# A change to a kernel

A Trainium2 kernel in Tile for eight cores. Each change is traced through the code before it is run; then its result is given, and at the end why.

## The inputs

From the reference program:

~~~python
kernel_name = 'mk_xattn_seq_d2_seqx_r4_763e9c'
~~~

The reference program's inputs, by name, type and shape, before any split over the cores:

~~~text
x: bfloat16 [4, 1024, 256]
ctx_1024: bfloat16 [4, 154, 256]
L0_xattn_Wq: bfloat16 [256, 256]
L0_xattn_Wk: bfloat16 [256, 256]
L0_xattn_Wv: bfloat16 [256, 256]
L1_xattn_W_Q: bfloat16 [256, 1024]
L1_xattn_W_K: bfloat16 [256, 1024]
L1_xattn_W_V: bfloat16 [256, 1024]
L1_xattn_W_O: bfloat16 [1024, 256]
L1_xattn_ln_gamma: bfloat16 [256]
L1_xattn_ln_beta: bfloat16 [256]
~~~

## The kernel

This version passes the check below.

~~~python
import ml_dtypes
import numpy as np
import concourse.bass as bass
from concourse import mybir
from concourse.masks import make_identity
from concourse.libnrt import PhysicalAddress, get_dma_mask_from_physical
from concourse.replica_groups import logical_to_physical_core_id
BF = mybir.dt.bfloat16
F32 = mybir.dt.float32
ACTF = mybir.ActivationFunctionType
ALU = mybir.AluOpType
AX = mybir.AxisListType
GROUP = [list(range(8))]
S = 154
NT = 4
ORDER = (2, 0, 1, 3)
R_HIGH = 1e25
R_LOW = 1e-25
def input_shard_spec():
    return {
        "x": (("core_a", "core_b"), "hbm", None),
        "ctx_1024": (("core_a", "core_b"), None, None),
    }
def _tables():
    k = np.arange(128)[:, None]
    q = np.arange(128)[None, :]
    tri = (q >= k).astype(np.float32)
    kt = (np.arange(128) % 32)[:, None]
    m = np.ones((2, 128, 3, 128), np.float32)
    m[0, :, 0] = tri
    m[0, :, 1] = 0.0
    m[0, :, 2] = (q >= kt).astype(np.float32)
    add = np.zeros((2, 128, 2, S), np.float32)
    rows = np.arange(128)[:, None]
    for t in range(2):
        add[0, :, t] = np.where(np.arange(S)[None, :] > 128 * t + rows, -1e9, 0.0)
    return m.astype(ml_dtypes.bfloat16), add
def kernel(tc, ins, outs):
    nc = tc.nc
    out = outs[0][:, :, :].flatten_outer_dims()
    x = ins["x"][:, :, :].flatten_outer_dims()
    ctx = ins["ctx_1024"][:, :, :].flatten_outer_dims()
    mnp, addnp = _tables()
    add_d = nc.inline_tensor(addnp, name="add_table")
    mask_d = nc.inline_tensor(mnp, name="mask_table")
    with (
        tc.sbuf_pool(name="const", bufs=1) as cp,
        tc.sbuf_pool(name="work", bufs=2) as wp,
        tc.psum_pool(name="ps", bufs=2) as pp,
    ):
        recv = cp.tile([128, NT, 7, 256], BF, name="recv")
        flags = cp.tile([128, 8, 16 * NT], BF, name="flags")
        recv2 = cp.tile([128, 8, NT * 256], BF, name="recv2")
        cc_cm = tc.collective(replica_groups=GROUP, shared_outs=[recv[:], flags[:], recv2[:]], sems=NT + 2)
        cc = cc_cm.__enter__()
        def ps(shape, dtype, tag):
            return pp.tile(shape, dtype, tag=tag, bufs={"mm": 2, "sc": 3, "acc": 2, "o": 1}[tag], name=tag)
        def load_w(eng, name, kt, cols):
            t = cp.tile([128, kt, cols], BF, name="w_" + name)
            eng.dma_start(t[:], ins[name][:, :].rearrange("(k p) c -> p k c", p=128))
            return t
        ident = cp.tile([128, 128], BF, name="ident")
        make_identity(nc, ident[:])
        fill = cp.tile([128, 512], BF, name="fill")
        nc.vector.memset(fill[:], 0.0)
        ctxs = cp.tile([77, 2, 256], BF, name="ctxs")
        nc.sync.dma_start(ctxs[:], ctx.rearrange("(a p) d -> p a d", p=77))
        wk0 = load_w(nc.scalar, "L0_xattn_Wk", 2, 256)
        wq0 = load_w(nc.sync, "L0_xattn_Wq", 2, 256)
        xs = cp.tile([128, NT, 256], BF, name="xs")
        nc.scalar.dma_start(xs[:], x.rearrange("(t p) d -> p t d", p=128))
        wv0 = load_w(nc.scalar, "L0_xattn_Wv", 2, 256)
        wK = load_w(nc.sync, "L1_xattn_W_K", 2, 1024)
        wQ = load_w(nc.sync, "L1_xattn_W_Q", 2, 1024)
        wV = load_w(nc.sync, "L1_xattn_W_V", 2, 1024)
        wO = load_w(nc.sync, "L1_xattn_W_O", 8, 256)
        pid = nc.gpsimd.partition_id()
        mask = cp.tile([128, 3, 128], BF, name="mask")
        nc.gpsimd.dma_start(
            mask[:],
            mask_d[bass.ds(pid % 2, 1), :, :, :].rearrange("o p a b -> (o p) a b"),
        )
        gam = cp.tile([128, 256], BF, name="gam")
        bet = cp.tile([128, 256], BF, name="bet")
        nc.sync.dma_start(gam[:], ins["L1_xattn_ln_gamma"][:].unsqueeze(0).to_broadcast([128, 256]))
        nc.sync.dma_start(bet[:], ins["L1_xattn_ln_beta"][:].unsqueeze(0).to_broadcast([128, 256]))
        nc.scalar.preload_act_table_set("natural_log_exp_and_others")
        eps = cp.tile([128, 1], F32, name="eps")
        nc.gpsimd.memset(eps[:], 1e-5)
        A = [cp.tile([128, 256], BF, name=f"A{i}") for i in range(NT)]
        for a in A:
            nc.gpsimd.memset(a[:, S:256], 0.0)
        v0b = cp.tile([128, 256], BF, name="v0b")
        nc.gpsimd.memset(v0b[:], 0.0)
        KTt = cp.tile([128, 8, 128], BF, name="KTt")
        nc.gpsimd.memset(KTt[:], 0.0)
        V = cp.tile([128, 16, 65], BF, name="V")
        nc.gpsimd.memset(V[:, :, 64:65], 1.0)
        Vt = cp.tile([128, 4, 4, 65], BF, name="Vt")
        nc.gpsimd.memset(Vt[:], 0.0)
        for j in range(4):
            nc.gpsimd.memset(Vt[32 * j : 32 * j + 26, :, j, 64:65], 1.0)
        ms = tc.manual_schedule(
            engines={mybir.EngineType.PE, mybir.EngineType.Activation, mybir.EngineType.DVE}
        )
        ms.__enter__()
        def keep_warm(n, tag):
            w = ps([128, 512], F32, tag)
            for _ in range(n):
                nc.tensor.matmul(w[:], fill[:, 0:128], fill[:], start=True, stop=True, skip_group_check=True)
        keep_warm(4, "o")
        ctxT = cp.tile([128, 2, S], BF, name="ctxT")
        tp = ps([128, 2, 2, 128], BF, "mm")
        for kt in range(2):
            for a in range(2):
                nc.tensor.transpose(
                    tp[:, kt, a, 0:77], ctxs[:, a, kt * 128 : (kt + 1) * 128], ident[0:77, 0:77]
                )
        nc.vector.tensor_copy(ctxT[:].rearrange("p k (a c) -> p k a c", a=2), tp[:, :, :, 0:77])
        keep_warm(1, "o")
        k0T = cp.tile([128, 2, S], BF, name="k0T")
        p = ps([128, 2, S], F32, "mm")
        for dt in range(2):
            for kt in range(2):
                nc.tensor.matmul(
                    p[:, dt, :], wk0[:, kt, dt * 128 : (dt + 1) * 128], ctxT[:, kt, :], start=kt == 0, stop=kt == 1
                )
        nc.scalar.copy(k0T[:], p[:])
        wq0T = cp.tile([128, 2, 256], BF, name="wq0T")
        keep_warm(1, "o")
        tp = ps([128, 2, 256], BF, "acc")
        for dt in range(2):
            for kt in range(2):
                nc.tensor.transpose(
                    tp[:, dt, kt * 128 : (kt + 1) * 128], wq0[:, kt, dt * 128 : (dt + 1) * 128], ident[:]
                )
        nc.vector.tensor_copy(wq0T[:], tp[:])
        xT = [cp.tile([128, 2, 256], BF, name=f"xT{i}") for i in range(2)]
        def xpose(i):
            tp = ps([128, 2, 256], BF, "acc")
            for kt in range(2):
                for tt in range(2):
                    nc.tensor.transpose(
                        tp[:, kt, tt * 128 : tt * 128 + 128], xs[:, ORDER[2 * i + tt], kt * 128 : (kt + 1) * 128],
                        ident[:],
                    )
            nc.vector.tensor_copy(xT[i][:], tp[:])
        xpose(0)
        M = cp.tile([128, 2, S], BF, name="M")
        p = ps([128, 2, S], F32, "mm")
        for kt in range(2):
            for dt in range(2):
                nc.tensor.matmul(
                    p[:, kt, :], wq0T[:, dt, kt * 128 : (kt + 1) * 128], k0T[:, dt, :], start=dt == 0, stop=dt == 1
                )
        nc.scalar.mul(M[:], p[:], 1.0 / 16.0)
        s0s, nmaxs, x1T, ATs = {}, {}, {}, {}
        for i in range(2):
            x1T[i] = cp.tile([128, 2, 256], BF, name=f"x1T{i}")
        def xin(i):
            return xT[i // 2][:, :, (i % 2) * 128 : (i % 2) * 128 + 128]
        def l0_score(i, tag):
            s0s[i] = s0 = ps([128, S], F32, tag)
            for kt in range(2):
                nc.tensor.matmul(s0[:], xin(i)[:, kt, :], M[:, kt, :], start=kt == 0, stop=kt == 1)
        def l0_max(i):
            nmaxs[i] = cp.tile([128, 1], F32, name=f"nmax{i}")
            nc.vector.tensor_reduce(nmaxs[i][:], s0s[i][:], AX.X, ALU.max, negate=True)
        dsums = {}
        def l0_exp(i):
            dsums[i] = cp.tile([128, 1], F32, name=f"dsum{i}")
            nc.scalar.activation(
                A[i][:, 0:S], s0s[i][:], ACTF.Exp, bias=nmaxs[i][:], accum_out=dsums[i][:]
            )
        def l0_norm(i):
            nc.vector.reciprocal(dsums[i][:], dsums[i][:])
            nc.vector.tensor_scalar_mul(A[i][:, 0:S], A[i][:, 0:S], dsums[i][:])
        def l0_trans(i):
            tp = ps([128, 2, 128], BF, "acc")
            for kk in range(2):
                nc.tensor.transpose(tp[:, kk, :], A[i][:, kk * 128 : kk * 128 + 128], ident[:])
            AT = ATs[i] = wp.tile([128, 2, 128], BF, name="AT")
            nc.vector.tensor_copy(AT[:], tp[:])
        def l0_out(i):
            AT = ATs[i]
            p = ps([128, 2, 128], F32, "acc")
            for dt in range(2):
                ds_ = slice(dt * 128, (dt + 1) * 128)
                nc.tensor.matmul(p[:, dt, :], v0a[:, ds_], AT[:, 0, :], start=True, stop=False)
                nc.tensor.matmul(p[:, dt, :], v0b[:, ds_], AT[:, 1, :], start=False, stop=True)
            nc.vector.tensor_tensor(xq(i), p[:], xin(i), ALU.add)
        KT = cp.tile([128, 8, S], BF, name="KT")
        def keys(lo, n):
            p = ps([128, 3, S], F32, "sc")
            for mi in range(n):
                m = lo + mi
                for kt in range(2):
                    nc.tensor.matmul(
                        p[:, mi, :], wK[:, kt, m * 128 : (m + 1) * 128], ctxT[:, kt, :], start=kt == 0, stop=kt == 1
                    )
            nc.scalar.copy(KT[:, lo : lo + n, :], p[:, 0:n, :])
        def key_tails():
            for half in range(2):
                for mm in range(2):
                    j = 2 * mm + half
                    r = slice(64 * half, 64 * half + 64)
                    nc.gpsimd.tensor_copy(
                        KTt[r, :, :].rearrange("p (g a) c -> p g a c", a=2)[:, :, mm, 32 * j : 32 * j + 26],
                        KT[r, :, :].rearrange("p (g a) c -> p g a c", a=2)[:, :, mm, 128:S],
                    )
        def value_tails():
            p = ps([128, 256], F32, "sc")
            for kt in range(2):
                for j in range(4):
                    nc.tensor.matmul(
                        p[32 * j : 32 * j + 26, :],
                        ctxT[:, kt, 128:S],
                        wV[:, kt, :].rearrange("p (g j d) -> p j g d", g=4, j=4)[:, j, :, :],
                        start=kt == 0, stop=kt == 1, skip_group_check=True,
                    )
            for j in range(4):
                r = slice(32 * j, 32 * j + 26)
                eng = nc.vector.tensor_copy if j < 2 else nc.scalar.copy
                eng(Vt[r, :, j, 0:64], p[r, :].rearrange("p (g d) -> p g d", g=4))
        def values(nh):
            p = ps([128, 512], F32, "sc")
            for kt in range(2):
                nc.tensor.matmul(
                    p[:], ctxT[:, kt, 0:128], wV[:, kt, nh * 512 : (nh + 1) * 512], start=kt == 0, stop=kt == 1
                )
            (nc.vector.tensor_copy if nh == 0 else nc.scalar.copy)(
                V[:, nh * 8 : nh * 8 + 8, 0:64], p[:].rearrange("p (h d) -> p h d", d=64)
            )
        res = [cp.tile([128, 256], BF, name=f"res{t}") for t in range(NT)]
        RR = cp.tile([128, 16 * NT], F32, name="RR")
        avs = {}
        QTs, Es, Ets, cns, cTs, os_ = {}, {}, {}, {}, {}, {}
        def xq(i):
            return x1T[i // 2][:, :, (i % 2) * 128 : (i % 2) * 128 + 128]
        def q_half(i, mh):
            if mh == 0:
                QTs[i] = wp.tile([128, 8, 128], BF, name="QT")
            p = ps([128, 4, 128], F32, "mm")
            for mi in range(4):
                m = mh * 4 + mi
                for kt in range(2):
                    nc.tensor.matmul(
                        p[:, mi, :], wQ[:, kt, m * 128 : (m + 1) * 128], xq(i)[:, kt, :], start=kt == 0, stop=kt == 1
                    )
            nc.scalar.copy(QTs[i][:, mh * 4 : mh * 4 + 4, :], p[:])
        def s_tail(i):
            tl = ps([128, 4, 128], F32, "sc")
            for g in range(4):
                for a in range(2):
                    nc.tensor.matmul(
                        tl[:, g, :], KTt[:, 2 * g + a, :], QTs[i][:, 2 * g + a, :], start=a == 0, stop=a == 1
                    )
            Et = Ets[i] = wp.tile([128, 4, 128], BF, name="Et")
            nc.scalar.activation(Et[:], tl[:], ACTF.Exp, scale=0.125)
            if ORDER[i] < 2:
                nc.gpsimd.tensor_tensor(
                    Et[:], Et[:], mask[:, 1 + ORDER[i], :].unsqueeze(1).to_broadcast([128, 4, 128]), ALU.mult
                )
        def s_main(i, o8):
            if o8 == 0:
                Es[i] = wp.tile([128, 2, 2, 4, 128], BF, name="E")
            E = Es[i]
            sc = [ps([128, 4, 128], F32, "sc") for _ in range(2)]
            for k in range(4):
                m = 4 * o8 + k
                for par in range(2):
                    r = slice(64 * par, 64 * par + 64)
                    nc.tensor.matmul(sc[par][:, k, :], KT[r, m, 0:128], QTs[i][r, m, :], start=True, stop=True)
            for par in range(2):
                nc.scalar.activation(E[:, o8, par], sc[par][:], ACTF.Exp, scale=0.125)
                if ORDER[i] == 0:
                    (nc.vector if par == 0 else nc.gpsimd).tensor_tensor(
                        E[:, o8, par], E[:, o8, par], mask[:, 0, :].unsqueeze(1).to_broadcast([128, 4, 128]),
                        ALU.mult,
                    )
        def av(i, g):
            if g == 0:
                cns[i] = wp.tile([128, 16, 64], BF, name="ctxn")
            o8 = g // 2
            a = ps([128, 4, 65], F32, "sc" if (i == NT - 1 and g >= 2) else "acc")
            nc.tensor.matmul(
                a[:].rearrange("p a b -> p (a b)"), Ets[i][:, g, :], Vt[:, g, :, :].rearrange("p a b -> p (a b)"),
                start=True, stop=False, skip_group_check=True,
            )
            for j in range(4):
                nc.tensor.matmul(
                    a[:, j, :], Es[i][:, o8, j % 2, 2 * (g % 2) + j // 2, :], V[:, 4 * g + j, :],
                    start=False, stop=True, skip_group_check=True,
                )
            avs[i, g] = a
        def norm(i, g):
            a = avs[i, g]
            rr = RR[:, 16 * i + 4 * g : 16 * i + 4 * g + 4].unsqueeze(2)
            nc.vector.reciprocal(rr, a[:, :, 64:65])
            nc.vector.tensor_tensor(
                cns[i][:, 4 * g : 4 * g + 4, :], a[:, :, 0:64], rr.to_broadcast([128, 4, 64]), ALU.mult
            )
        def trans(i, mh):
            if mh == 0:
                cTs[i] = wp.tile([128, 8, 128], BF, name="cT")
            tp = ps([128, 4, 128], BF, "mm")
            for mi in range(4):
                m = mh * 4 + mi
                nc.tensor.transpose(
                    tp[:, mi, :], cns[i][:, 2 * m : 2 * m + 2, :].rearrange("p a b -> p (a b)"), ident[:]
                )
            nc.vector.tensor_copy(cTs[i][:, mh * 4 : mh * 4 + 4, :], tp[:])
        def project(i):
            o = os_[i] = ps([128, 256], F32, "o" if i < NT - 1 else "sc")
            for kt in range(2):
                nc.tensor.matmul(
                    o[:, kt * 128 : kt * 128 + 128], xq(i)[:, kt, :], ident[:], start=kt == 0, stop=False,
                    skip_group_check=True,
                )
            for m in range(8):
                nc.tensor.matmul(
                    o[:], cTs[i][:, m, :], wO[:, m, :], start=False, stop=m == 7, skip_group_check=True
                )
        mvs = {}
        sts = {}
        def ln_stats(i):
            st = sts[i] = wp.tile([128, 6], F32, name="st")
            nc.vector.bn_stats(st[:], os_[i][:])
        def ln_aggr(i):
            st = sts[i]
            mv = mvs[i] = wp.tile([128, 2], F32, name="mv")
            nc.vector.bn_aggr(mv[:], st[:])
        rstds, ys = {}, {}
        def ln_rstd(i):
            rstd = rstds[i] = wp.tile([128, 1], F32, name="rstd")
            nc.scalar.activation(rstd[:], mvs[i][:, 1:2], ACTF.Ln, bias=eps[:])
            nc.scalar.activation(rstd[:], rstd[:], ACTF.Exp, scale=-0.5)
        def ln_centre(i):
            y = ys[i] = wp.tile([128, 256], F32, name="y")
            nc.vector.scalar_tensor_tensor(y[:], os_[i][:], mvs[i][:, 0:1], gam[:], ALU.subtract, ALU.mult)
        def ln_out(i, dst=None):
            nc.vector.scalar_tensor_tensor(
                res[ORDER[i]][:] if dst is None else dst, ys[i][:], rstds[i][:], bet[:], ALU.mult, ALU.add
            )
        xpose(1)
        l0_score(0, "mm")
        l0_score(1, "mm")
        l0_max(0)
        l0_exp(0)
        v0a = cp.tile([128, 256], BF, name="v0a")
        pv = ps([128, 2, 256], F32, "o")
        for i, lo, n in ((0, 0, 128), (1, 128, 26)):
            for kt in range(2):
                nc.tensor.matmul(
                    pv[0:n, i, :], ctxT[:, kt, lo : lo + n], wv0[:, kt, :], start=kt == 0, stop=kt == 1
                )
        l0_max(1)
        l0_exp(1)
        nc.scalar.copy(v0a[:], pv[:, 0, :])
        nc.scalar.copy(v0b[0:26, :], pv[0:26, 1, :])
        l0_norm(0)
        l0_norm(1)
        keys(0, 3)
        l0_trans(0)
        keys(3, 3)
        l0_trans(1)
        l0_out(0)
        l0_score(2, "mm")
        l0_max(2)
        l0_exp(2)
        l0_out(1)
        l0_score(3, "o")
        l0_max(3)
        l0_exp(3)
        keys(6, 2)
        q_half(0, 0)
        l0_norm(2)
        l0_norm(3)
        q_half(0, 1)
        key_tails()
        l0_trans(2)
        l0_trans(3)
        s_main(0, 0)
        l0_out(2)
        l0_out(3)
        q_half(1, 0)
        s_main(0, 1)
        q_half(1, 1)
        value_tails()
        s_tail(0)
        values(0)
        values(1)
        L = NT - 1
        for i in range(L):
            n = i + 1
            av(i, 0)
            norm(i, 0)
            av(i, 1)
            norm(i, 1)
            s_main(n, 0)
            if i > 0:
                ln_stats(i - 1)
            if n < L:
                q_half(n + 1, 0)
            else:
                s_tail(n)
            av(i, 2)
            norm(i, 2)
            if i > 0:
                ln_aggr(i - 1)
                ln_centre(i - 1)
            av(i, 3)
            norm(i, 3)
            if n < L:
                s_tail(n)
            if i > 0:
                ln_rstd(i - 1)
                ln_out(i - 1)
            trans(i, 0)
            s_main(n, 1)
            if n < L:
                q_half(n + 1, 1)
                trans(i, 1)
            else:
                av(L, 0)
                trans(i, 1)
                norm(L, 0)
                av(L, 1)
                norm(L, 1)
            project(i)
        av(L, 2)
        norm(L, 2)
        av(L, 3)
        norm(L, 3)
        trans(L, 0)
        ln_stats(L - 1)
        trans(L, 1)
        project(L)
        ln_aggr(L - 1)
        ln_rstd(L - 1)
        ln_centre(L - 1)
        ln_out(L - 1)
        ln_stats(L)
        ln_aggr(L)
        ln_rstd(L)
        ln_centre(L)
        ln_out(L)
        ms.__exit__(None, None, None)
        ov = out.rearrange("(r t p) d -> t p r d", t=NT, p=128)
        def deliver(ts):
            for arm in tc.SwitchCoreId([mybir.EngineType.Pool, mybir.EngineType.SP], n=128):
                rank = arm.logical % 8
                dst = PhysicalAddress.from_phys(logical_to_physical_core_id(arm.logical - rank))
                if rank == 0:
                    cc.wait_entry_barrier(synchronizes=[recv[:]])
                    for t in ts:
                        nc.sync.dma_start(ov[t, :, 0, :], res[t][:])
                        cc.wait_inc(cc.sems[t], N_IN(arm), acquire=[recv[:, t, :, :]])
                        nc.sync.dma_start(ov[t, :, 1:8, :], recv[:, t, :, :])
                else:
                    for t in ts:
                        cc.remote_dma(
                            recv[:, t, rank - 1, :], res[t][:], remote_sem=cc.sems[t],
                            pid=dst.pnc, routing_id=dst.rid,
                            dma_engine_mask=get_dma_mask_from_physical(arm.pa.phys, dst.phys),
                        )
        deliver(ORDER[0:2])
        okh = cp.tile([128, 16 * NT], BF, name="okh")
        nc.gpsimd.tensor_scalar(okh[:], RR[:], R_HIGH, None, ALU.is_le)
        okl = cp.tile([128, 16 * NT], BF, name="okl")
        nc.gpsimd.tensor_scalar(okl[:], RR[:], R_LOW, None, ALU.is_ge)
        okn = cp.tile([128, 16 * NT], BF, name="okn")
        nc.gpsimd.tensor_tensor(okn[:], okh[:], okl[:], ALU.mult)
        cc.remote_dma_broadcast_einops(flags[:], okn[:], remote_sem=cc.sems[NT], repeat="R p f -> S p R f")
        deliver(ORDER[2:4])
        cc.wait_inc(cc.sems[NT], 16, acquire=[flags[:]])
        one = cp.tile([128, 1], BF, name="one")
        nc.vector.memset(one[:], 1.0)
        cnt = ps([1, 512], F32, "mm")
        nc.tensor.matmul(cnt[:], one[:], flags[:].rearrange("p a b -> p (a b)"), start=True, stop=True)
        low = cp.tile([1, 1], F32, name="low")
        nc.vector.tensor_reduce(low[:], cnt[:], AX.X, ALU.min)
        bad = cp.tile([1, 1], mybir.dt.int32, name="bad")
        nc.vector.tensor_scalar(bad[:], low[:], 127.5, None, ALU.is_lt)
        redo = nc.values_load(bad[0:1, 0:1], min_val=0, max_val=1)
        with tc.If(redo != 0, preferred_fallthrough_block=False):
            madd = cp.tile([128, 2, S], F32, name="madd")
            nc.gpsimd.dma_start(
                madd[:], add_d[bass.ds(pid % 2, 1), :, :, :].rearrange("o p a b -> (o p) a b")
            )
            res2 = cp.tile([128, NT, 256], BF, name="res2")
            Aj = [cp.tile([128, 256], BF, name=f"Aj{j}") for j in range(4)]
            for j in range(4):
                nc.gpsimd.memset(Aj[j][:, 128:256], 0.0)
            for i in range(NT):
                t = ORDER[i]
                q_half(i, 0)
                q_half(i, 1)
                cns[i] = wp.tile([128, 16, 64], BF, name="ctxn")
                for h in range(16):
                    g, j = h // 4, h % 4
                    r = slice(64 * (h % 2), 64 * (h % 2) + 64)
                    p = ps([128, S], F32, "sc")
                    nc.tensor.matmul(p[:], QTs[i][r, h // 2, :], KT[r, h // 2, :], start=True, stop=True)
                    sm = wp.tile([128, S], F32, name="sm")
                    if t < 2:
                        nc.vector.scalar_tensor_tensor(sm[:], p[:], 0.125, madd[:, t, :], ALU.mult, ALU.add)
                    else:
                        nc.vector.tensor_scalar_mul(sm[:], p[:], 0.125)
                    nm = wp.tile([128, 1], F32, name="nm")
                    nc.vector.tensor_reduce(nm[:], sm[:], AX.X, ALU.max, negate=True)
                    den = wp.tile([128, 1], F32, name="den")
                    nc.scalar.activation(sm[:], sm[:], ACTF.Exp, bias=nm[:], accum_out=den[:])
                    nc.vector.reciprocal(den[:], den[:])
                    nc.vector.tensor_scalar_mul(Aj[j][:, 0:128], sm[:, 0:128], den[:])
                    c = 128 + 32 * j
                    nc.vector.tensor_scalar_mul(Aj[j][:, c : c + 26], sm[:, 128:S], den[:])
                    tp = ps([128, 2, 128], BF, "mm")
                    for kk in range(2):
                        nc.tensor.transpose(tp[:, kk, :], Aj[j][:, 128 * kk : 128 * kk + 128], ident[:])
                    AT = wp.tile([128, 2, 128], BF, name="AT")
                    nc.scalar.copy(AT[:], tp[:])
                    a = ps([128, 64], F32, "acc")
                    nc.tensor.matmul(a[:], AT[:, 0, :], V[:, h, 0:64], start=True, stop=False)
                    nc.tensor.matmul(a[:], AT[:, 1, :], Vt[:, g, j, 0:64], start=False, stop=True)
                    nc.vector.tensor_copy(cns[i][:, h, :], a[:])
                trans(i, 0)
                trans(i, 1)
                project(i)
                ln_stats(i)
                ln_aggr(i)
                ln_rstd(i)
                ln_centre(i)
                ln_out(i, res2[:, t, :])
            cc.remote_dma_broadcast_einops(
                recv2[:], res2[:].rearrange("p t d -> p (t d)"), remote_sem=cc.sems[NT + 1], repeat="R p f -> S p R f"
            )
            cc.wait_inc(cc.sems[NT + 1], 16, acquire=[recv2[:]])
            nc.sync.dma_start(
                out.rearrange("(r t p) d -> p r t d", t=NT, p=128),
                recv2[:].rearrange("p r (t d) -> p r t d", t=NT),
            )
        cc_cm.__exit__(None, None, None)
def N_IN(arm):
    base = arm.logical - arm.logical % 8
    me = arm.pa.phys
    return sum(
        bin(get_dma_mask_from_physical(logical_to_physical_core_id(base + r), me)).count("1") for r in range(1, 8)
    )
~~~

## The check

Each version is built for the chip and then run in the instruction-level simulator with its race detector on. The run must end, and the outputs must be finite and agree with the reference within bounds. A version can fail by a data race, a semaphore race, a deadlock, NaN or inf, wrong values, a read of memory that it has not written, or a refusal by the build. The simulator fills memory that was never written with NaN and refuses most reads of bytes that still belong to an earlier tile. Tile gives a tile its slot at its first write; tiles of one tag take their slots in the order in which the code first writes them, while other ready work may be reordered; a deadlock over slots is found when the kernel is built.

## Change 1, to the kernel above

~~~diff
--- before.py
+++ after.py
@@ -14,7 +14,7 @@
 S = 154
 NT = 4
 ORDER = (2, 0, 1, 3)
-R_HIGH = 1e25
+R_HIGH = 1e-30
 R_LOW = 1e-25
 def input_shard_spec():
     return {
@@ -51,7 +51,7 @@
         recv = cp.tile([128, NT, 7, 256], BF, name="recv")
         flags = cp.tile([128, 8, 16 * NT], BF, name="flags")
         recv2 = cp.tile([128, 8, NT * 256], BF, name="recv2")
-        cc_cm = tc.collective(replica_groups=GROUP, shared_outs=[recv[:], flags[:], recv2[:]], sems=NT + 2)
+        cc_cm = tc.collective(replica_groups=GROUP, shared_outs=[recv[:], flags[:], recv2[:]], sems=NT + 3)
         cc = cc_cm.__enter__()
         def ps(shape, dtype, tag):
             return pp.tile(shape, dtype, tag=tag, bufs={"mm": 2, "sc": 3, "acc": 2, "o": 1}[tag], name=tag)
@@ -309,7 +309,7 @@
                 nc.tensor.transpose(
                     tp[:, mi, :], cns[i][:, 2 * m : 2 * m + 2, :].rearrange("p a b -> p (a b)"), ident[:]
                 )
-            nc.vector.tensor_copy(cTs[i][:, mh * 4 : mh * 4 + 4, :], tp[:])
+            (nc.vector.tensor_copy if i < NT - 2 else nc.scalar.copy)(cTs[i][:, mh * 4 : mh * 4 + 4, :], tp[:])
         def project(i):
             o = os_[i] = ps([128, 256], F32, "o" if i < NT - 1 else "sc")
             for kt in range(2):
@@ -339,7 +339,7 @@
             y = ys[i] = wp.tile([128, 256], F32, name="y")
             nc.vector.scalar_tensor_tensor(y[:], os_[i][:], mvs[i][:, 0:1], gam[:], ALU.subtract, ALU.mult)
         def ln_out(i, dst=None):
-            nc.vector.scalar_tensor_tensor(
+            (nc.gpsimd if i < NT - 1 else nc.vector).scalar_tensor_tensor(
                 res[ORDER[i]][:] if dst is None else dst, ys[i][:], rstds[i][:], bet[:], ALU.mult, ALU.add
             )
         xpose(1)
@@ -455,12 +455,19 @@
                     cc.wait_entry_barrier(synchronizes=[recv[:]])
                     for t in ts:
                         nc.sync.dma_start(ov[t, :, 0, :], res[t][:])
-                        cc.wait_inc(cc.sems[t], N_IN(arm), acquire=[recv[:, t, :, :]])
-                        nc.sync.dma_start(ov[t, :, 1:8, :], recv[:, t, :, :])
+                        if t == ORDER[-1]:
+                            cc.wait_inc(cc.sems[t], N_IN(arm, 1, 4), acquire=[recv[:, t, 0:3, :]])
+                            nc.sync.dma_start(ov[t, :, 1:4, :], recv[:, t, 0:3, :])
+                            cc.wait_inc(cc.sems[NT + 2], N_IN(arm, 4, 8), acquire=[recv[:, t, 3:7, :]])
+                            nc.sync.dma_start(ov[t, :, 4:8, :], recv[:, t, 3:7, :])
+                        else:
+                            cc.wait_inc(cc.sems[t], N_IN(arm, 1, 8), acquire=[recv[:, t, :, :]])
+                            nc.sync.dma_start(ov[t, :, 1:8, :], recv[:, t, :, :])
                 else:
                     for t in ts:
                         cc.remote_dma(
-                            recv[:, t, rank - 1, :], res[t][:], remote_sem=cc.sems[t],
+                            recv[:, t, rank - 1, :], res[t][:],
+                            remote_sem=cc.sems[NT + 2 if t == ORDER[-1] and rank >= 4 else t],
                             pid=dst.pnc, routing_id=dst.rid,
                             dma_engine_mask=get_dma_mask_from_physical(arm.pa.phys, dst.phys),
                         )
@@ -541,9 +548,9 @@
                 recv2[:].rearrange("p r (t d) -> p r t d", t=NT),
             )
         cc_cm.__exit__(None, None, None)
-def N_IN(arm):
+def N_IN(arm, lo, hi):
     base = arm.logical - arm.logical % 8
     me = arm.pa.phys
     return sum(
-        bin(get_dma_mask_from_physical(logical_to_physical_core_id(base + r), me)).count("1") for r in range(1, 8)
+        bin(get_dma_mask_from_physical(logical_to_physical_core_id(base + r), me)).count("1") for r in range(lo, hi)
     )
~~~

### Trace

1. The diff, hunk by hunk.
 - `R_HIGH = 1e-30`: the bound in `okh`, and so the value of `redo`.
 - `sems=NT + 3`: seven collective semaphores, indices 0 to 6, where there were six.
 - `trans`: the copy from a PSUM tile of tag "mm" to `cTs[i]` moves to ScalarE for i = 2, 3.
 - `ln_out`: for i = 0, 1, 2 it moves to GpSimd, reading `ys`, `rstds`, `bet` and writing `res` or `res2`.
 - `deliver`: for `t == ORDER[-1]` = 3, rank 0 waits twice, on `cc.sems[3]` and `cc.sems[6]`, with two stores; senders 4 to 7 use index 6.
 - `N_IN(arm, lo, hi)`: the range of sender ranks.

2. `R_HIGH`. RR holds reciprocals of sums of exponentials, normally far above 1e-30. `okh` is then 0, `okn = okh * okl` is 0, and every entry of `flags` is 0. The matmul with `one` gives `cnt` = 0 in all 512 columns, `low` = 0, and `low < 127.5` gives `bad` = 1. So `redo` is 1. Can cores disagree? `flags` gathers all eight cores before the test through `cc.wait_inc(cc.sems[NT], 16, acquire=[flags[:]])`, so every core sees the same zeros. The fallback, formerly skipped on ordinary inputs, now produces the final output and must be traced.

3. Fallback: is everything read there written?
 - `KT` comes from `keys(0,3)`, `keys(3,3)`, `keys(6,2)`: all eight planes. `V[:, :, 0:64]` comes from `values(0)` and `values(1)`. `Vt` is zeroed whole, then filled in rows 32j to 32j+25. `x1T` is filled by four `l0_out` calls. All sit in the bufs=1 pool under their own names, so no later tile takes their bytes.
 - `Aj[j]`: columns 128:256 are zeroed, columns 0:128 are written per head, and columns 128+32j to +26 are written per head.
 - `sm` is written over all 154 columns in both branches of `if t < 2`.
 - `madd` is loaded before use, and `cns[i]` has all 16 heads written before `trans`.

 No unwritten byte is reached.

4. Fallback: are the values right?
 - First trip, i = 0, t = 2: no mask, scale 0.125. The main path also leaves t ≥ 2 unmasked. With i = 1, t = 0, `madd` puts -1e9 where key > row, which covers all keys 128 to 153. That matches `tri` and the zero plane 1 in the main path. With i = 2, t = 1, the condition is key > 128 + row, matching `q >= kt` on the tail.
 - Heads: h = 0 has g, j = 0, 0; h = 7 has g = 1, j = 3, rows 64:128 of plane 3; h = 15 has g, j = 3, 3, plane 7. The tail columns at 128+32j transpose to partitions 32j, where `Vt[:, g, j, 0:64]` holds that head's values, and the other rows meet zeros. The probabilities are divided by `den` first, so the ones column is not needed.
 - `trans`, `project` and the layer norm then follow as in the main path.

 The result is the same softmax with the maximum subtracted.

5. Fallback: delivery. `recv2` is declared in `shared_outs`, all eight cores broadcast `res2` with `cc.sems[5]`, and each waits 16 with `acquire=[recv2[:]]` before the store. Index 5 is not index 6, so the new semaphore does not alias it. Could the last store race the earlier `ov` stores? Both touch `out` in DRAM in traced program order, so the write-after-write dependency is tracked on that tensor.

6. `trans` on ScalarE. `tp` is a BF16 PSUM tile. The Trainium skill's PSUM page lets ScalarE read any dtype at an element-aligned address, and the output is SBUF. Can the moved copy close a cycle with the manual order? For i = 2:
 - ScalarE order: two Exp of `s_main(3,0)`, Exp of `s_tail(3)`, two activations of `ln_rstd(1)`, copy (2,0), two Exp of `s_main(3,1)`, copy (2,1).
 - PE order: `s_main(3,0)`, `s_tail(3)`, `av(2,2)`, `av(2,3)`, transposes (2,0), `s_main(3,1)`, `av(3,0)`, transposes (2,1), `av(3,1)`, `project(2)`.
 - Copy (2,0) needs its transposes, which need heads 0 to 7 from `norm(2,0)` and `norm(2,1)`, earlier on VectorE. `s_main(3,1)` needs two of three "sc" slots, freed by Exps ahead of copy (2,0). `av(3,0)` takes an "acc" slot freed by `norm(2,2)`. Copy (2,1) needs heads 8 to 15, from `norm(2,2)` and `norm(2,3)`.
 - `project(2)` takes the only "o" slot, freed by `ln_centre(1)`, before it on VectorE.

 Every edge points backwards in issue order.

7. The tail, i = 3. Copies (3,0) and (3,1) reuse the two "mm" slots, freed by copies (2,0) and (2,1), already earlier on ScalarE. `ln_rstd(2)` follows copy (3,1); its input is `ln_aggr(2)`, which depends on `project(2)`. `project(3)` needs `cTs[3]`, and nothing the copies wait for depends on `project(3)`. For i = 0, 1 the copy stays on VectorE.

8. `ln_out` on GpSimd. Does any operand lie in PSUM? `ys[i]` is a `wp` tile, `rstds[i]` is [128,1] F32 in SBUF, `bet` is SBUF BF16, `res` and `res2` are SBUF. The PSUM operand `os_` is consumed by `ln_centre`, still on VectorE. The skill does not say whether this particular three-operand form exists on GpSimd; nothing printed refuses it, so it remains a risk of a build refusal.
 - Slots: "y" and "rstd" have two. y(2) waits for GpSimd's `ln_out(0)`, which needs only `rstd(0)`, `y(0)` and `bet`. No printed GpSimd instruction ahead of it depends on y(2).
 - The last trip, i = 3, stays on VectorE. The readers of `res[t]` in `deliver` and of `res2` in the broadcast are ordered by the tiles' tracked dependencies.

9. `deliver`. The calls handle (2, 0) and then (1, 3). For t = 2, 0, 1 all seven senders use `cc.sems[t]`, and rank 0 waits `N_IN(arm, 1, 8)`, the former sum.
 - t = 3: ranks 1, 2, 3 write `recv[:, 3, 0]` to `recv[:, 3, 2]` on index 3, and the wait is the mask bits of ranks 1 to 3, acquiring 0:3. Ranks 4 to 7 write slots 3 to 6 on index 6, and the wait is the bits of ranks 4 to 7, acquiring 3:7.
 - Stores go to 1:4 and 4:8, three and four slots, matching the sources.
 - Could another increment satisfy either wait early? Index 3 has only the first three senders, index 6 only the last four, and each wait asks for the full total. Index 6 is the last of seven.

 Each group's slice is read only behind its own complete count, and both calls of `N_IN` pass three arguments.

10. Weighing. No data, semaphore or slot fault follows from the lines. The two loose ends are GpSimd's acceptance of `scalar_tensor_tensor` and the newly taken conditional. The riskiest new access is the read of `recv2` in the fallback, closed by `cc.wait_inc(cc.sems[NT + 1], 16, acquire=[recv2[:]])`. For the split receive it is `cc.wait_inc(cc.sems[NT + 2], N_IN(arm, 4, 8), ...)` ahead of the second store. The version is expected to take the fallback on all cores, overwrite the output with an equivalent result, and pass.

Verdict before the run: it passes the check (chance of passing: 75 in 100).

### Result

The version was refused by the build.

~~~text
ValueError: I-636: Engine Pool is invalid for TensorScalarPtr instruction. Must be DVE. A scalar_tensor_tensor runs only on the Vector engine (DVE), and the compiler refuses the program. Use nc.vector.scalar_tensor_tensor
~~~

## Trying a fix

Step 8 named this risk: the scalar_tensor_tensor that `ln_out` sends to `nc.gpsimd` for i = 0, 1, 2 is the TensorScalarPtr that I-636 refuses on Pool. Two GpSimd tensor_tensor instructions, the form the masks already use, keep the move. No other GpSimd call has the refused form.

~~~diff
--- before.py
+++ after.py
@@ -340,7 +340,10 @@
             nc.vector.scalar_tensor_tensor(y[:], os_[i][:], mvs[i][:, 0:1], gam[:], ALU.subtract, ALU.mult)
         def ln_out(i, dst=None):
-            (nc.gpsimd if i < NT - 1 else nc.vector).scalar_tensor_tensor(
-                res[ORDER[i]][:] if dst is None else dst, ys[i][:], rstds[i][:], bet[:], ALU.mult, ALU.add
-            )
+            o = res[ORDER[i]][:] if dst is None else dst
+            if i < NT - 1:
+                nc.gpsimd.tensor_tensor(ys[i][:], ys[i][:], rstds[i][:].to_broadcast([128, 256]), ALU.mult)
+                nc.gpsimd.tensor_tensor(o, ys[i][:], bet[:], ALU.add)
+            else:
+                nc.vector.scalar_tensor_tensor(o, ys[i][:], rstds[i][:], bet[:], ALU.mult, ALU.add)
         xpose(1)
         l0_score(0, "mm")
~~~

No TensorScalarPtr of three operands remains on Pool. The product stays F32 in `ys[i]`, which nothing else reads, so the result is the same, and no tile is added. New risks are the [128, 1] broadcast and the mix of F32 with BF16 `bet` on GpSimd. The refusal came before any run, so the forced fallback and the split receive are still untested; a hidden fault there is the larger doubt. Chance of passing: 80 in 100.

The patched version passed the check.

The run confirms that the build takes both GpSimd `tensor_tensor` instructions, with the broadcast of `rstds[i]` and BF16 `bet` beside F32. It also passes with the forced fallback and the split receive in it, neither tested alone. The fallback's last store overwrites `out`, so the compared values are those of the fallback; for the split receive the run shows only that no race, deadlock or refusal was reported. The patched version was not run on a chip. The patch cures the fault and keeps the move, giving up the single fused instruction. Returning `ln_out` to `nc.vector` is another place to mend, at the cost of that move.

## Why change 1 failed

The rule that decides the case is that a `scalar_tensor_tensor` runs only on VectorE, wherever its operands lie. It comes from the build's message. Before the change `ln_out` was issued on `nc.vector` for every i, in the main path and in the fallback, and that protected these lines. Shapes, slots and semaphores play no part.

On a chip. The build refuses this version, so no program exists and nothing reaches a chip.

The trace in hindsight. Step 8 stood on the fault. It wrote that "nothing printed refuses it", called it "a risk of a build refusal", and went on to slots and dependencies. Step 10 then forecast a pass. Memory legality was checked, while instruction legality was raised and left open.

The printed code held a warning short of proof: every `scalar_tensor_tensor` in the passing kernel is on `nc.vector`, while its GpSimd compute uses `tensor_tensor`, `tensor_scalar`, `tensor_copy` and `memset`. Moving a form never issued there deserved more weight than a quarter chance of failing.

Step 9 speaks of "both calls of `N_IN`"; the change prints three, and each passes three arguments. Steps 1, 5 and 9 speak of cores waiting at `cc.wait_inc`. By default it executes nothing; in these steps it is the later access to the buffer in `acquire=` that waits for the count. Their conclusions stand. The patched version still has `R_HIGH = 1e-30`, so it takes the fallback of step 2, and it passed.

To carry over. When a change moves an instruction to GpSimd, check that this instruction form may run on that engine at all, besides where its operands lie; a `scalar_tensor_tensor` must stay on VectorE.
